# A change to a kernel

A Trainium2 kernel in raw Bass. Each change is traced through the code before it is run; then its result is given, and at the end why.

## The inputs

From the reference program:

~~~python
kernel_name = 'mk_adaln_ffn_d1_seqx_r8_0ed05b'
~~~

The reference program's inputs, by name, type and shape:

~~~text
x: float32 [2, 512, 128]
cond_512: float32 [2, 64]
L0_cond_down_project: float32 [128, 32]
L0_cond_down_gamma: float32 [64, 32]
L0_cond_down_beta: float32 [64, 32]
L0_cond_up_project: float32 [32, 128]
L0_cond_up_gamma: float32 [64, 128]
L0_cond_up_beta: float32 [64, 128]
L0_ffn_gate_W: float32 [8, 128]
L0_ffn_w1_e: float32 [8, 128, 512]
L0_ffn_w3_e: float32 [8, 128, 512]
L0_ffn_w2_e: float32 [8, 512, 128]
L0_ffn_w1_s: float32 [8, 128, 64]
L0_ffn_w3_s: float32 [8, 128, 64]
L0_ffn_w2_s: float32 [8, 64, 128]
~~~

## The kernel

This version passes the check below.

~~~python
from contextlib import ExitStack
import concourse.bass as bass
from concourse import mybir
F32 = mybir.dt.float32
F32R = mybir.dt.float32r
BF16 = mybir.dt.bfloat16
I32 = mybir.dt.int32
U32 = mybir.dt.uint32
ALU = mybir.AluOpType
ACT = mybir.ActivationFunctionType
AX = mybir.AxisListType.X
P = 128
TOPK = 2
RING = 4
AHEAD = 3
RAW = 4
def build(nc, x_cols, params, w13, w2, out, B):
    D, T = x_cols.shape
    S = T // B
    TT = T // P
    TB = S // P
    E = w13.shape[1] - 1
    F = w13.shape[2] // 2
    FC = F // P
    H = 32
    C = 64
    SHARED = E
    UNITS = B * FC
    NT = TOPK * TT + E - 1
    NTP = NT + NT % 2
    PAIRS = TOPK * TT
    ALPHA = 0.5
    GATE_SHARED = ALPHA / E
    MODS = 2 * H + 2 * D
    AT_MODS, AT_COND, AT_DOWN, AT_UP = 0, MODS, MODS + B, MODS + B + H
    AT_GATE = AT_UP + D
    assert D == P and S == F == 512 and UNITS == 8 and NT == 23 and AT_GATE + E == params.shape[1]
    with ExitStack() as ctx:
        def sb(name, shape, dt=F32):
            return ctx.enter_context(nc.sbuf_tensor(name, shape, dt))
        def psum(name, shape, dt=F32):
            return ctx.enter_context(nc.psum_tensor(name, shape, dt))
        def sem(name):
            return ctx.enter_context(nc.semaphore(name))
        x2_rows = nc.dram_tensor("x2_rows", [T, 2 * D], F32R, kind="Internal").ap()
        sum_b = nc.dram_tensor("sum_b", [T + P, D], F32, kind="Internal").ap()
        sums = [out, sum_b]
        raw = sb("raw", [P, RAW, 3 * F])
        w13_hi = sb("w13_hi", [P, E + 1, 2 * F], F32R)
        w13_lo = sb("w13_lo", [P, E + 1, 2 * F], F32R)
        w2_parts = sb("w2_parts", [P, E + 1, FC, 2, D], F32R)
        pr = sb("pr", [P, params.shape[1]])
        xT = sb("xT", [P, T])
        cond_wide = sb("cond_wide", [C, B, P])
        w_down = sb("w_down", [P, B, H])
        w_up = sb("w_up", [H, B, D])
        small = sb("small", [P, T])
        inner = small[0:H]
        yT = small[:, 0:S]
        x2T = sb("x2T", [P, T])
        x2h = sb("x2h", [P, T], F32R)
        x2l = sb("x2l", [P, T], F32R)
        x2_parts = sb("x2_parts", [P, TT, 2, D], F32R)
        ident = sb("ident", [P, P])
        ident_r = sb("ident_r", [P, P], F32R)
        zeros = sb("zeros", [P, D])
        warm = sb("warm", [P, 512], BF16)
        desc = sb("desc", [P, E])
        thresholds = sb("thresholds", [P, TT])
        tile_iota = sb("tile_iota", [P, NTP])
        slot_iota = sb("slot_iota", [P, P])
        token_iota = sb("token_iota", [P, TT])
        dump_row = sb("dump_row", [P, 1])
        before = sb("before", [P, P], BF16)
        ones = sb("ones", [P, P], BF16)
        top = sb("top", [P, TOPK, TT])
        below = sb("below", [P, TOPK, TT, E])
        left = sb("left", [P, TT, E])
        cand = sb("cand", [P, TT, E])
        best = sb("best", [P, TT])
        chosen = sb("chosen", [P, TOPK, TT, E])
        sel = sb("sel", [P, TT, E], BF16)
        exps = sb("exps", [P, TT, E])
        exp_second = sb("exp_second", [P, TT])
        total = sb("total", [P, TT])
        gates = sb("gates", [P, TOPK, TT])
        filled = sb("filled", [P, E, TT])
        base = sb("base", [P, 4, 4 + E])
        place = sb("place", [P, TT, E])
        place_of = sb("place_of", [P, TOPK, TT, E])
        pos_f = sb("pos_f", [P, PAIRS])
        pos = sb("pos", [P, PAIRS], I32)
        in_tile = sb("in_tile", [P, PAIRS], I32)
        tile_at = sb("tile_at", [P, PAIRS], I32)
        hot_slot = x2_parts[:].rearrange("p j k d -> p (j k) d")
        hot_tile = sb("hot_tile", [P, PAIRS, NTP])
        payload = sb("payload", [P, PAIRS, 3], F32R)
        spread = sb("spread", [P, PAIRS, 3, NTP], F32R)
        slot_info = sb("slot_info", [P, 3, NTP])
        passed = sb("passed", [P, NTP, E])
        expert_of = sb("expert_of", [P, NTP])
        empty = sb("empty", [P, NTP])
        src_idx = sb("src_idx", [P, NTP], U32)
        dst_idx = sb("dst_idx", [P, NTP], U32)
        slot_gate = sb("slot_gate", [P, NTP])
        tile_expert = sb("tile_expert", [P, NTP], I32)
        xg = sb("xg", [P, RING, 2 * D], F32R)
        xs = sb("xs", [P, 2, 2, P], F32R)
        silu = sb("silu", [P, 2, F])
        h = sb("h", [P, 2, F])
        hh = sb("hh", [P, 2, F], F32R)
        hl = sb("hl", [P, 2, F], F32R)
        y_main = small[:, S:S + 2 * D].rearrange("p (s d) -> p s d", s=2)
        y = small[:, S + 2 * D:S + 4 * D].rearrange("p (s d) -> p s d", s=2)
        shared_rows = x2T[:].rearrange("p (j d) -> p j d", d=D)
        gu = psum("gu", [P, 4, 512])
        hT = psum("hT", [P, 2, 512])
        y_end = {NT - 2: gu[:, 2 + NT % 2], NT - 1: gu[:, NT % 2]}
        px = psum("px", [P, 512])
        py = psum("py", [P, 512])
        params_in, x_in = sem("params_in"), sem("x_in")
        w13_in = [sem(f"w13_in{r}") for r in range(RAW)]
        w2_in = [sem(f"w2_in{r}") for r in range(RAW)]
        consts, consts_step, warm_ready = sem("consts"), sem("consts_step"), sem("warm_ready")
        hi_done = sem("hi_done")
        lo_vector, lo_pool = sem("lo_vector"), sem("lo_pool")
        cond_ready, mods_done, scaled = sem("cond_ready"), sem("mods_done"), sem("scaled")
        down_ready, up_ready = sem("down_ready"), sem("up_ready")
        inner_done, relu_done, adapted = sem("inner_done"), sem("relu_done"), sem("adapted")
        x2_done, x2h_done, x2l_done = sem("x2_done"), sem("x2h_done"), sem("x2l_done")
        rows_turned, rows_done, x2_stored = sem("rows_turned"), sem("rows_done"), sem("x2_stored")
        step_done, gate_done, slot_done = sem("step_done"), sem("gate_done"), sem("slot_done")
        logits_done, below_done, second_done, exps_done = (
            sem("logits_done"), sem("below_done"), sem("second_done"), sem("exps_done"))
        sel_done, places_done, hot_done, dispatched = (
            sem("sel_done"), sem("places_done"), sem("hot_done"), sem("dispatched"))
        src_ready, dst_ready, experts_ready = sem("src_ready"), sem("dst_ready"), sem("experts_ready")
        g_done, u_done, silu_done, h_done = sem("g_done"), sem("u_done"), sem("silu_done"), sem("h_done")
        hh_done, hl_done = sem("hh_done"), sem("hl_done")
        unit_added = sem("unit_added")
        yT_copied, y_turned, shared_done = sem("yT_copied"), sem("y_turned"), sem("shared_done")
        gathered = [sem(f"gathered{r}") for r in range(RING)]
        scattered = [sem(f"scattered{s}") for s in range(2)]
        xT_done, xs_done, hT_done, y_done, y_main_done, y_out = (
            sem("xT_done"), sem("xs_done"), sem("hT_done"), sem("y_done"), sem("y_main_done"), sem("y_out"))
        sums_set, zeros_set, merged = sem("sums_set"), sem("zeros_set"), sem("merged")
        block = ctx.enter_context(nc.Block())
        def expert_at(n):
            return SHARED if n == 0 else n - 1
        def lo_count(n):
            if n in LO_ON_POOL:
                return lo_pool, 2 * (LO_ON_POOL.index(n) + 1)
            return lo_vector, 2 * sum(m not in LO_ON_POOL for m in range(n + 1))
        def w2_raw(r):
            return raw[:, r, 2 * F:3 * F].rearrange("p (c d) -> p c d", c=FC)
        def tile_loop(eng, first, last, step):
            rounds = (last - first + 1) // RING
            with eng.Fori(0, rounds) as i:
                for k in range(RING):
                    step(RING * i + (first + k), i + (first + k) // RING, (first + k) % RING)
            for t in range(first + RING * rounds, last + 1):
                step(t, t // RING, t % RING)
        @block.sync
        def _(sp):
            sp.dma_start(pr[:], params).then_inc(params_in, 16)
            sp.dma_start(xT[:], x_cols).then_inc(x_in, 16)
            for n in range(E + 1):
                e, r = expert_at(n), n % RAW
                if n >= RAW:
                    split_by, count = lo_count(n - RAW)
                    sp.wait_ge(split_by, count)
                sp.dma_start(raw[:, r, 0:2 * F], w13[:, e]).then_inc(w13_in[r], 16)
                sp.dma_start(raw[:, r, 2 * F:3 * F], w2[:, e]).then_inc(w2_in[r], 16)
                if n == 2:
                    sp.wait_ge(consts, 1)
                    sp.dma_start(out[T:T + P], zeros[:]).then_inc(zeros_set, 16)
                    sp.dma_start(sum_b.rearrange("(a p) d -> p a d", p=P),
                                 zeros[:].unsqueeze(1).to_broadcast([P, TT + 1, D])).then_inc(zeros_set, 16)
                for b in range(B if n == SUMS_AFTER else 0):
                    sp.wait_ge(shared_done, b + 1)
                    sp.dma_start(out[S * b:S * b + S].rearrange("(j p) d -> p j d", p=P),
                                 shared_rows[:, TB * b:TB * b + TB]).then_inc(sums_set, 16)
                for b in range(B if n == STORE_AFTER else 0):
                    sp.wait_ge(rows_done, b + 1)
                    sp.dma_start(x2_rows.rearrange("(j p) d -> p j d", p=P)[:, TB * b:TB * b + TB].bitcast(F32),
                                 x2_parts[:, TB * b:TB * b + TB].rearrange("p j k d -> p j (k d)").bitcast(F32)
                                 ).then_inc(x2_stored, 16)
            sp.wait_ge(sums_set, 16 * B)
            sp.wait_ge(zeros_set, 16 * 2)
            sp.wait_ge(x2_stored, 16 * B)
        @block.gpsimd
        def _(pool):
            nc.gpsimd.memset(warm[:], 0.0).then_inc(warm_ready, 1)
            nc.gpsimd.memset(ident[:], 0.0).then_inc(consts_step, 1)
            nc.gpsimd.memset(before[:], 0.0).then_inc(consts_step, 1)
            nc.gpsimd.memset(ones[:], 1.0).then_inc(consts_step, 1)
            pool.wait_ge(consts_step, 3)
            nc.gpsimd.affine_select(out=ident[:], in_=ident[:], compare_op=ALU.not_equal, fill=1.0,
                                    base=0, pattern=[[-1, P]], channel_multiplier=1).then_inc(consts_step, 1)
            nc.gpsimd.affine_select(out=before[:], in_=before[:], compare_op=ALU.is_ge, fill=1.0,
                                    base=0, pattern=[[-1, P]], channel_multiplier=1).then_inc(consts_step, 1)
            pool.wait_ge(consts_step, 5)
            nc.gpsimd.tensor_copy(ident_r[:], ident[:]).then_inc(consts_step, 1)
            for ap, pattern, start, per_partition in (
                (desc[:], [[-1, E]], E, 0),
                (thresholds[:], [[P, TT]], 0, 0),
                (tile_iota[:], [[1, NTP]], 0, 0),
                (slot_iota[:], [[1, P]], 0, 0),
                (token_iota[:], [[P, TT]], 1, 1),
                (dump_row[:], [[0, 1]], T + 1, 1),
            ):
                nc.gpsimd.iota(ap, pattern=pattern, base=start, channel_multiplier=per_partition,
                               allow_small_or_imprecise_dtypes=True).then_inc(consts_step, 1)
            nc.gpsimd.memset(zeros[:], 0.0).then_inc(consts_step, 1)
            pool.wait_ge(consts_step, 13)
            for k in range(TOPK):
                nc.gpsimd.tensor_copy(payload[:, TT * k:TT * k + TT, 0], token_iota[:]).then_inc(consts_step, 1)
            pool.wait_ge(consts_step, 15)
            nc.gpsimd.memset(thresholds[:, 0:1], -1.0).then_inc(consts, 1)
            def weights_lo(n, part):
                e, r = expert_at(n), n % RAW
                pool.wait_ge(hi_done, 2 * n + part + 1)
                if part == 0:
                    nc.gpsimd.tensor_tensor(w13_lo[:, e], raw[:, r, 0:2 * F], w13_hi[:, e].bitcast(F32),
                                            ALU.subtract).then_inc(lo_pool, 1)
                else:
                    nc.gpsimd.tensor_tensor(w2_parts[:, e, :, 1], w2_raw(r), w2_parts[:, e, :, 0].bitcast(F32),
                                            ALU.subtract).then_inc(lo_pool, 1)
            def unit_lo(u):
                pool.wait_ge(hh_done, u + 1)
                nc.gpsimd.tensor_tensor(hl[:, u % 2], h[:, u % 2], hh[:, u % 2].bitcast(F32),
                                        ALU.subtract).then_inc(hl_done, 1)
            for n in (0, 1):
                weights_lo(n, 0)
                weights_lo(n, 1)
            unit_lo(0)
            unit_lo(1)
            unit_lo(2)
            weights_lo(2, 0)
            unit_lo(3)
            def gather(t):
                if t >= RING:
                    pool.wait_ge(xT_done, t - RING + 1)
                nc.gpsimd.indirect_dma_start(
                    out=xg[:, t % RING], out_offset=None, in_=x2_rows,
                    in_offset=bass.IndirectOffsetOnAxis(ap=src_idx[:, t:t + 1], axis=0),
                ).then_inc(gathered[t % RING], 16)
            def scatter_add(t):
                pool.wait_ge(y_out, t + 1)
                if t >= 2:
                    pool.wait_ge(scattered[t % 2], 16 * (t // 2))
                nc.gpsimd.indirect_dma_start(
                    out=sums[t % 2], out_offset=bass.IndirectOffsetOnAxis(ap=dst_idx[:, t:t + 1], axis=0),
                    in_=y[:, t % 2], in_offset=None, compute_op=ALU.add,
                ).then_inc(scattered[t % 2], 16)
            pool.wait_ge(x2_stored, 16 * B)
            pool.wait_ge(src_ready, 1)
            gather(0)
            gather(1)
            weights_lo(2, 1)
            weights_lo(4, 0)
            gather(2)
            gather(3)
            weights_lo(4, 1)
            for t in range(4, RING + AHEAD - 1):
                gather(t)
            weights_lo(6, 0)
            gather(RING + AHEAD - 1)
            weights_lo(6, 1)
            pool.wait_ge(dst_ready, 1)
            pool.wait_ge(zeros_set, 16 * 2)
            pool.wait_ge(sums_set, 16 * B)
            for t in range(NT):
                if t + RING + AHEAD < NT:
                    gather(t + RING + AHEAD)
                scatter_add(t)
            pool.wait_ge(scattered[0], 16 * ((NT + 1) // 2))
            pool.wait_ge(scattered[1], 16 * (NT // 2))
            pool.dma_start(out[0:T], sum_b[0:T], accum_op=ALU.add,
                           max_dma_last_dim=8192).then_inc(merged, 16)
            pool.wait_ge(merged, 16)
        @block.scalar
        def _(act):
            def weights_hi(n, part):
                e, r = expert_at(n), n % RAW
                if part == 0:
                    act.wait_ge(w13_in[r], 16 * (n // RAW + 1))
                    nc.scalar.activation(w13_hi[:, e], raw[:, r, 0:2 * F], ACT.Copy).then_inc(hi_done, 1)
                else:
                    act.wait_ge(w2_in[r], 16 * (n // RAW + 1))
                    nc.scalar.activation(w2_parts[:, e, :, 0], w2_raw(r), ACT.Copy).then_inc(hi_done, 1)
            def silu_g(n, s):
                act.wait_ge(g_done, n + 1)
                nc.scalar.activation(silu[:, s], gu[:, s], ACT.Silu).then_inc(silu_done, 1)
            def rows_out(b):
                act.wait_ge(rows_turned, b + 1)
                nc.scalar.activation(x2_parts[:, TB * b:TB * b + TB].rearrange("p j k d -> p (j k d)"),
                                     hT[:].rearrange("p k c -> p (k c)"), ACT.Copy).then_inc(rows_done, 1)
            def unit_hi(u):
                act.wait_ge(h_done, u + 1)
                if u >= 2:
                    act.wait_ge(unit_added, u - 1)
                nc.scalar.activation(hh[:, u % 2], h[:, u % 2], ACT.Copy).then_inc(hh_done, 1)
            def shared_out(b):
                act.wait_ge(y_turned, b + 1)
                nc.scalar.activation(shared_rows[:, TB * b:TB * b + TB].rearrange("p j d -> p (j d)"), py[:],
                                     ACT.Copy).then_inc(shared_done, 1)
            weights_hi(0, 0)
            weights_hi(0, 1)
            for b in range(B):
                act.wait_ge(x2_done, b + 1)
                nc.scalar.activation(x2h[:, S * b:S * b + S], x2T[:, S * b:S * b + S], ACT.Copy).then_inc(x2h_done, 1)
            weights_hi(1, 0)
            weights_hi(1, 1)
            act.wait_ge(below_done, 1)
            nc.scalar.activation(exps[:], below[:, 0], ACT.Exp).then_inc(exps_done, 1)
            silu_g(0, 0)
            rows_out(0)
            unit_hi(0)
            silu_g(1, 1)
            rows_out(1)
            for u in range(2, UNITS):
                if u < SILU_FIRST_FROM:
                    unit_hi(u - 1)
                    silu_g(u, u % 2)
                else:
                    silu_g(u, u % 2)
                    if u == UNITS - 1:
                        weights_hi(5, 0)
                    unit_hi(u - 1)
                if u in (2, 3, 4):
                    weights_hi(u, 0)
                    weights_hi(u, 1)
            def split_x(t, s):
                act.wait_ge(xT_done, t + 1)
                nc.scalar.activation(xs[:, s].rearrange("p k q -> p (k q)"), px[:, 0:2 * P],
                                     ACT.Copy).then_inc(xs_done, 1)
            def split_h(t, s):
                act.wait_ge(hT_done, t + 1)
                nc.scalar.activation(hh[:, s], hT[:, s], ACT.Copy).then_inc(hh_done, 1)
            def y_first(t, s, acc=py):
                act.wait_ge(y_done, t + 1)
                nc.scalar.activation(y_main[:, s], acc[:, 0:D], ACT.Copy).then_inc(y_main_done, 1)
            split_x(0, 0)
            unit_hi(UNITS - 1)
            shared_out(0)
            def step(t, turn, r):
                s = r % 2
                silu_g(UNITS + t, s)
                split_x(t + 1, 1 - s)
                if not isinstance(t, int) or t >= 1:
                    split_h(t - 1, 1 - s)
                if not isinstance(t, int) or t >= 2:
                    y_first(t - 2, s)
            for t in range(LOOP_FROM):
                step(t, t // RING, t % RING)
                if t == 1:
                    shared_out(1)
                for n, part in HI_AFTER_TILE.get(t, ()):
                    weights_hi(n, part)
            tile_loop(act, LOOP_FROM, NT - 2, step)
            silu_g(UNITS + NT - 1, (NT - 1) % 2)
            split_h(NT - 2, (NT - 2) % 2)
            y_first(NT - 3, (NT - 3) % 2)
            split_h(NT - 1, (NT - 1) % 2)
            y_first(NT - 2, (NT - 2) % 2, y_end[NT - 2])
            y_first(NT - 1, (NT - 1) % 2, y_end[NT - 1])
        @block.vector
        def _(dve):
            tt, ts, stt = nc.vector.tensor_tensor, nc.vector.tensor_scalar, nc.vector.scalar_tensor_tensor
            reduce = nc.vector.tensor_reduce
            steps, gate_steps, slot_steps = [0], [0], [0]
            def gate_step(ins):
                gate_steps[0] += 1
                ins.then_inc(gate_done, 1)
            def slot_step(ins):
                slot_steps[0] += 1
                ins.then_inc(slot_done, 1)
            def step_on(ins, wait=True):
                steps[0] += 1
                ins.then_inc(step_done, 1)
                if wait:
                    dve.wait_ge(step_done, steps[0])
            def wide(a):
                return a.unsqueeze(2).to_broadcast([P, TT, E])
            def weights_lo(n, part):
                e, r = expert_at(n), n % RAW
                dve.wait_ge(hi_done, 2 * n + part + 1)
                if part == 0:
                    tt(w13_lo[:, e], raw[:, r, 0:2 * F], w13_hi[:, e].bitcast(F32), ALU.subtract).then_inc(lo_vector, 1)
                else:
                    tt(w2_parts[:, e, :, 1], w2_raw(r), w2_parts[:, e, :, 0].bitcast(F32),
                       ALU.subtract).then_inc(lo_vector, 1)
            def unit_mix(u):
                dve.wait_ge(u_done, u + 1)
                dve.wait_ge(silu_done, u + 1)
                if u >= 2:
                    dve.wait_ge(hl_done, u - 1)
                stt(h[:, u % 2], silu[:, u % 2], GATE_SHARED, gu[:, 2 + u % 2], ALU.mult, ALU.mult).then_inc(h_done, 1)
            def unit_lo(u):
                dve.wait_ge(hh_done, u + 1)
                dve.wait_ge(hl_done, u)
                tt(hl[:, u % 2], h[:, u % 2], hh[:, u % 2].bitcast(F32), ALU.subtract).then_inc(hl_done, 1)
            def yT_out(b):
                dve.wait_ge(unit_added, FC * (b + 1))
                if b:
                    dve.wait_ge(y_turned, b)
                tt(yT, hT[:, b], xT[:, S * b:S * b + S], ALU.add).then_inc(yT_copied, 1)
            dve.wait_ge(params_in, 16)
            nc.vector.tensor_copy(cond_wide[:], pr[0:C, AT_COND:AT_COND + B].unsqueeze(2).to_broadcast([C, B, P])
                                  ).then_inc(cond_ready, 1)
            dve.wait_ge(mods_done, 1)
            tt(w_down[:], gu[:, 2:4, 0:H], pr[:, AT_DOWN:AT_DOWN + H].unsqueeze(1).to_broadcast([P, B, H]),
               ALU.mult).then_inc(scaled, 1)
            step_on(nc.vector.memset(base[:], 0.0), wait=False)
            dve.wait_ge(scaled, 1)
            tt(w_down[:], w_down[:], gu[:, 2:4, H:2 * H], ALU.add).then_inc(down_ready, 1)
            dve.wait_ge(mods_done, 2)
            tt(w_up[:], gu[0:H, 0:2, 2 * H:2 * H + D], pr[0:H, AT_UP:AT_UP + D].unsqueeze(1).to_broadcast([H, B, D]),
               ALU.mult).then_inc(scaled, 1)
            dve.wait_ge(scaled, 2)
            tt(w_up[:], w_up[:], gu[0:H, 0:2, 2 * H + D:2 * H + 2 * D], ALU.add).then_inc(up_ready, 1)
            for b in range(B):
                dve.wait_ge(inner_done, b + 1)
                ts(inner[:, S * b:S * b + S], gu[0:H, 2 + b], 0.0, None, ALU.max).then_inc(relu_done, 1)
            dve.wait_ge(x_in, 16)
            for b in range(B):
                dve.wait_ge(adapted, b + 1)
                tt(x2T[:, S * b:S * b + S], hT[:, b], xT[:, S * b:S * b + S], ALU.add).then_inc(x2_done, 1)
            for b in range(B):
                dve.wait_ge(x2h_done, b + 1)
                tt(x2l[:, S * b:S * b + S], x2T[:, S * b:S * b + S], x2h[:, S * b:S * b + S].bitcast(F32),
                   ALU.subtract).then_inc(x2l_done, 1)
            dve.wait_ge(consts, 1)
            desc_w = desc[:].unsqueeze(1).to_broadcast([P, TT, E])
            def pick(k, logits, signal):
                step_on(reduce(top[:, k], logits, AX, ALU.max))
                tt(below[:, k], logits, wide(top[:, k]), ALU.subtract).then_inc(signal, 1)
                dve.wait_ge(signal, 1)
                step_on(stt(cand[:], below[:, k], 0.0, desc_w, ALU.is_equal, ALU.mult))
                step_on(reduce(best[:], cand[:], AX, ALU.max))
                step_on(tt(chosen[:, k], cand[:], wide(best[:]), ALU.is_equal))
            dve.wait_ge(logits_done, 1)
            pick(0, px[:, 0:TT * E].rearrange("p (j e) -> p j e", e=E), below_done)
            step_on(stt(left[:], chosen[:, 0], -1e30, below[:, 0], ALU.mult, ALU.add))
            pick(1, left[:], second_done)
            tt(sel[:], chosen[:, 0], chosen[:, 1], ALU.add).then_inc(sel_done, 1)
            unit_mix(0)
            dve.wait_ge(exps_done, 1)
            gate_step(reduce(total[:], exps[:], AX, ALU.add))
            gate_step(tt(left[:], exps[:], chosen[:, 1], ALU.mult))
            dve.wait_ge(places_done, 1)
            slot_step(tt(filled[:], px[:, TT * E:TT * E + E].unsqueeze(2).to_broadcast([P, E, TT]),
                         thresholds[:].unsqueeze(1).to_broadcast([P, E, TT]), ALU.is_gt))
            dve.wait_ge(gate_done, gate_steps[0])
            gate_step(nc.vector.reciprocal(total[:], total[:]))
            gate_step(reduce(exp_second[:], left[:], AX, ALU.add))
            dve.wait_ge(slot_done, slot_steps[0])
            slot_step(reduce(base[:, 0, 4:], filled[:], AX, ALU.add))
            dve.wait_ge(gate_done, gate_steps[0])
            gate_step(ts(gates[:, 0], total[:], 1.0 - ALPHA, None, ALU.mult))
            dve.wait_ge(slot_done, slot_steps[0])
            slot_step(tt(base[:, 1, 4:], base[:, 0, 4:], base[:, 0, 3:3 + E], ALU.add))
            gate_step(stt(gates[:, 1], total[:], 1.0 - ALPHA, exp_second[:], ALU.mult, ALU.mult))
            dve.wait_ge(slot_done, slot_steps[0])
            slot_step(tt(base[:, 2, 4:], base[:, 1, 4:], base[:, 1, 2:2 + E], ALU.add))
            dve.wait_ge(gate_done, gate_steps[0])
            flat_gates = gates[:].rearrange("p k j -> p (k j)")
            gate_step(nc.vector.tensor_copy(payload[:, :, 1], flat_gates))
            dve.wait_ge(slot_done, slot_steps[0])
            slot_step(tt(base[:, 3, 4:], base[:, 2, 4:], base[:, 2, 0:E], ALU.add))
            dve.wait_ge(gate_done, gate_steps[0])
            gate_step(tt(payload[:, :, 2], flat_gates, payload[:, :, 1].bitcast(F32), ALU.subtract))
            dve.wait_ge(slot_done, slot_steps[0])
            slot_step(stt(place[:], base[:, 3, 3:3 + E].unsqueeze(1).to_broadcast([P, TT, E]), float(P),
                          px[:, 0:TT * E].rearrange("p (j e) -> p j e", e=E), ALU.mult, ALU.add))
            unit_mix(1)
            dve.wait_ge(slot_done, slot_steps[0])
            slot_step(tt(place_of[:], chosen[:], place[:].unsqueeze(1).to_broadcast([P, TOPK, TT, E]), ALU.mult))
            dve.wait_ge(slot_done, slot_steps[0])
            slot_step(reduce(pos_f[:], place_of[:].rearrange("p k j e -> p (k j) e"), AX, ALU.add))
            dve.wait_ge(slot_done, slot_steps[0])
            slot_step(nc.vector.tensor_copy(pos[:], pos_f[:]))
            dve.wait_ge(slot_done, slot_steps[0])
            slot_step(ts(tile_at[:], pos[:], P.bit_length() - 1, None, ALU.logical_shift_right))
            slot_step(ts(in_tile[:], pos[:], P - 1, None, ALU.bitwise_and))
            dve.wait_ge(slot_done, slot_steps[0])
            slot_step(tt(hot_tile[:], tile_at[:].unsqueeze(2).to_broadcast([P, PAIRS, NTP]),
                         tile_iota[:].unsqueeze(1).to_broadcast([P, PAIRS, NTP]), ALU.is_equal))
            unit_mix(2)
            dve.wait_ge(gate_done, gate_steps[0])
            dve.wait_ge(slot_done, slot_steps[0])
            slot_step(tt(spread[:], hot_tile[:].unsqueeze(2).to_broadcast([P, PAIRS, 3, NTP]),
                         payload[:].bitcast(F32).unsqueeze(3).to_broadcast([P, PAIRS, 3, NTP]), ALU.mult))
            dve.wait_ge(x2_stored, 16 * B)
            for k in range(TOPK):
                tt(hot_slot[:, TT * k:TT * k + TT], in_tile[:, TT * k:TT * k + TT].unsqueeze(2).to_broadcast([P, TT, P]),
                   slot_iota[:].unsqueeze(1).to_broadcast([P, TT, P]), ALU.is_equal).then_inc(hot_done, 1)
                if k == 0:
                    unit_mix(3)
            step_on(tt(passed[:], tile_iota[:].unsqueeze(2).to_broadcast([P, NTP, E]),
                       base[:, 3, 4:].unsqueeze(1).to_broadcast([P, NTP, E]), ALU.is_ge))
            step_on(reduce(expert_of[:], passed[:], AX, ALU.add))
            ts(tile_expert[:], expert_of[:], float(E - 1), None, ALU.min).then_inc(experts_ready, 1)
            unit_mix(4)
            dve.wait_ge(dispatched, 1)
            step_on(nc.vector.tensor_copy(slot_info[:], px[:, 0:3 * NTP].rearrange("p (c t) -> p c t", c=3)))
            ts(src_idx[:], slot_info[:, 0], -1.0, 0.0, ALU.add, ALU.max).then_inc(src_ready, 1)
            step_on(tt(slot_gate[:], slot_info[:, 1], slot_info[:, 2], ALU.add), wait=False)
            step_on(ts(empty[:], slot_info[:, 0], 0.0, dump_row[:, 0:1], ALU.is_equal, ALU.mult))
            stt(dst_idx[:], slot_info[:, 0], -1.0, empty[:], ALU.add, ALU.add).then_inc(dst_ready, 1)
            for u in range(5, UNITS):
                unit_mix(u)
                unit_lo(u - 1)
                if u == YT_AFTER:
                    yT_out(0)
            unit_lo(UNITS - 1)
            def mix(t, s):
                dve.wait_ge(u_done, UNITS + t + 1)
                dve.wait_ge(silu_done, UNITS + t + 1)
                stt(h[:, s], silu[:, s], slot_gate[:, bass.ds(t, 1)], gu[:, 2 + s], ALU.mult,
                    ALU.mult).then_inc(h_done, 1)
            def split_h(t, s):
                dve.wait_ge(hh_done, UNITS + t + 1)
                tt(hl[:, s], hT[:, s], hh[:, s].bitcast(F32), ALU.subtract).then_inc(hl_done, 1)
            def y_rows(t, s, sent, acc=py):
                dve.wait_ge(y_main_done, t + 1)
                if sent is not None:
                    dve.wait_ge(scattered[s], 16 * sent)
                tt(y[:, s], y_main[:, s], acc[:, D:2 * D], ALU.add).then_inc(y_out, 1)
            def step(t, turn, r):
                s = r % 2
                mix(t, s)
                if not isinstance(t, int) or t >= 1:
                    split_h(t - 1, 1 - s)
                if not isinstance(t, int) or t >= 4:
                    y_rows(t - 2, s, RING // 2 * turn + r // 2 - 1)
                elif t >= 2:
                    y_rows(t - 2, s, None)
            for t in range(LOOP_FROM):
                step(t, t // RING, t % RING)
                for n, part in LO_AFTER_TILE.get(t, ()):
                    weights_lo(n, part)
                if t == 0:
                    yT_out(1)
            tile_loop(dve, LOOP_FROM, NT - 1, step)
            split_h(NT - 1, (NT - 1) % 2)
            y_rows(NT - 2, (NT - 2) % 2, (NT - 2) // 2, y_end[NT - 2])
            y_rows(NT - 1, (NT - 1) % 2, (NT - 1) // 2, y_end[NT - 1])
        @block.tensor
        def _(pe):
            mm = nc.tensor.matmul
            def busy(count):
                for _ in range(count):
                    mm(py[:], warm[:, 0:P], warm[:], start=True, stop=True)
            pe.wait_ge(warm_ready, 1)
            busy(WARM)
            pe.wait_ge(cond_ready, 1)
            for bank, part in ((2, slice(0, 2 * H)), (0, slice(2 * H, MODS))):
                for b in range(B):
                    i = mm(gu[:, bank + b, part], cond_wide[:, b], pr[0:C, part], start=True, stop=True)
                i.then_inc(mods_done, 1)
                busy(WARM_MODS)
            pe.wait_ge(x_in, 16)
            pe.wait_ge(down_ready, 1)
            for b in range(B):
                mm(gu[0:H, 2 + b], w_down[:, b], xT[:, S * b:S * b + S], start=True, stop=True).then_inc(inner_done, 1)
            pe.wait_ge(up_ready, 1)
            for b in range(B):
                pe.wait_ge(relu_done, b + 1)
                mm(hT[:, b], w_up[:, b], inner[:, S * b:S * b + S], start=True, stop=True).then_inc(adapted, 1)
            for j in range(TT):
                if j % TB == 0:
                    busy(WARM_LOGITS)
                pe.wait_ge(x2_done, j // TB + 1)
                i = mm(px[:, E * j:E * j + E], x2T[:, P * j:P * j + P], pr[:, AT_GATE:AT_GATE + E],
                       start=True, stop=True)
            i.then_inc(logits_done, 1)
            def unit1(u):
                b, c, s = u // FC, u % FC, u % 2
                pe.wait_ge(x2l_done, b + 1)
                if u >= 2:
                    pe.wait_ge(h_done, u - 1)
                tokens = slice(S * b, S * b + S)
                for part, done in ((0, g_done), (1, u_done)):
                    cols = slice(F * part + P * c, F * part + P * c + P)
                    acc = gu[:, 2 * part + s]
                    mm(acc, w13_hi[:, SHARED, cols], x2h[:, tokens], start=True, stop=False)
                    mm(acc, w13_hi[:, SHARED, cols], x2l[:, tokens], start=False, stop=False)
                    mm(acc, w13_lo[:, SHARED, cols], x2h[:, tokens], start=False, stop=True).then_inc(done, 1)
            def unit2(u):
                b, c, s = u // FC, u % FC, u % 2
                pe.wait_ge(hl_done, u + 1)
                hi, lo = w2_parts[:, SHARED, c, 0], w2_parts[:, SHARED, c, 1]
                mm(hT[:, b], hi, hh[:, s], start=(c == 0), stop=False)
                mm(hT[:, b], lo, hh[:, s], start=False, stop=False)
                mm(hT[:, b], hi, hl[:, s], start=False, stop=(c == FC - 1)).then_inc(unit_added, 1)
            def turn_y(b):
                pe.wait_ge(yT_copied, b + 1)
                if b:
                    pe.wait_ge(shared_done, b)
                for j in range(TB):
                    i = nc.tensor.transpose(py[:, P * j:P * j + P], yT[:, P * j:P * j + P], ident[:])
                i.then_inc(y_turned, 1)
            def turn_rows(b):
                pe.wait_ge(x2l_done, b + 1)
                if b:
                    pe.wait_ge(rows_done, b)
                for j in range(TB):
                    for k, part in enumerate((x2h, x2l)):
                        i = nc.tensor.transpose(
                            hT[:, j // 2, 256 * (j % 2) + P * k:256 * (j % 2) + P * k + P].bitcast(F32R),
                            part[:, S * b + P * j:S * b + P * j + P], ident_r[:])
                i.then_inc(rows_turned, 1)
            pe.wait_ge(consts, 1)
            split_by, count = lo_count(0)
            pe.wait_ge(split_by, count)
            turn_rows(0)
            unit1(0)
            pe.wait_ge(sel_done, 1)
            places = px[:, 0:TT * E].rearrange("p (j e) -> p j e", e=E)
            mm(places, before[:], sel[:], start=True, stop=False)
            for by in range(1, TT):
                mm(places[:, by:], ones[:], sel[:, 0:TT - by], start=False, stop=(by == TT - 1))
            for j in range(TT):
                i = mm(px[:, TT * E:TT * E + E], ones[:], sel[:, j], start=(j == 0), stop=(j == TT - 1))
            i.then_inc(places_done, 1)
            turn_rows(1)
            unit1(1)
            unit1(2)
            pe.wait_ge(rows_done, B)
            unit2(0)
            unit1(3)
            unit2(1)
            unit1(4)
            unit2(2)
            for n in range(PAIRS):
                pe.wait_ge(hot_done, n // TT + 1)
                i = mm(px[:, 0:3 * NTP], hot_slot[:, n], spread[:, n].rearrange("p c t -> p (c t)"),
                       start=(n == 0), stop=(n == PAIRS - 1))
                if n == TT - 1:
                    unit1(5)
            i.then_inc(dispatched, 1)
            unit2(3)
            unit1(6)
            unit1(7)
            unit2(4)
            def transpose_x(t, turn, r):
                pe.wait_ge(gathered[r], 16 * (turn + 1))
                for k in range(2):
                    i = nc.tensor.transpose(px[:, P * k:P * k + P].bitcast(F32R), xg[:, r, P * k:P * k + P], ident_r[:])
                i.then_inc(xT_done, 1)
            expert = [pe.alloc_register(f"expert{r}") for r in range(RING)]
            def load_expert(t, r):
                pe.reg_load(expert[r], tile_expert[0:1, bass.ds(t, 1)])
            def layer1(t, r, load=True):
                e, s = pe.snap(expert[r], min_val=0, max_val=E), r % 2
                pe.wait_ge(xs_done, t + 1)
                for part, done in ((0, g_done), (1, u_done)):
                    if part and load:
                        load_expert(t + 1, (r + 1) % RING)
                    acc = gu[:, 2 * part + s]
                    cols = slice(part * F, part * F + F)
                    mm(acc, xs[:, s, 0], w13_hi[:, bass.ds(e, 1), cols], start=True, stop=False)
                    mm(acc, xs[:, s, 0], w13_lo[:, bass.ds(e, 1), cols], start=False, stop=False)
                    mm(acc, xs[:, s, 1], w13_hi[:, bass.ds(e, 1), cols], start=False, stop=True).then_inc(done, 1)
            def transpose_h(t, s):
                pe.wait_ge(h_done, UNITS + t + 1)
                for c in range(FC):
                    i = nc.tensor.transpose(hT[:, s, P * c:P * c + P], h[:, s, P * c:P * c + P], ident[:])
                i.then_inc(hT_done, 1)
            def layer2(t, r, first=False, acc=py):
                e, s = pe.snap(expert[r], min_val=0, max_val=E), r % 2
                pe.wait_ge(hl_done, UNITS + t + 1)
                if first:
                    pe.wait_ge(shared_done, B)
                elif acc is py:
                    pe.wait_ge(y_out, t)
                for c in range(FC):
                    f = slice(P * c, P * c + P)
                    mm(acc[:, 0:2 * D], hh[:, s, f],
                       w2_parts[:, bass.ds(e, 1), c].rearrange("p e k d -> p (e k d)"), start=(c == 0), stop=False)
                    i = mm(acc[:, 0:D], hl[:, s, f],
                           w2_parts[:, bass.ds(e, 1), c, 0].rearrange("p e d -> p (e d)"),
                           start=False, stop=(c == FC - 1))
                i.then_inc(y_done, 1)
            def step(t, turn, r):
                layer1(t, r)
                if not isinstance(t, int) or t >= 1:
                    transpose_x(t + 1, turn + (r + 1) // RING, (r + 1) % RING)
                    transpose_h(t - 1, (r + 1) % 2)
                if not isinstance(t, int) or t >= 2:
                    layer2(t - 2, (r + 2) % RING, first=isinstance(t, int) and t == 2)
            pe.wait_ge(src_ready, 1)
            transpose_x(0, 0, 0)
            unit2(5)
            turn_y(0)
            pe.wait_ge(experts_ready, 1)
            load_expert(0, 0)
            pe.wait_ge(h_done, UNITS - 1)
            for t in range(LOOP_FROM):
                split_by, count = lo_count(t)
                pe.wait_ge(split_by, count)
                split_by, count = lo_count(t + 1)
                pe.wait_ge(split_by, count - 1)
                step(t, t // RING, t % RING)
                if t == 0:
                    transpose_x(1, 0, 1)
                    unit2(UNITS - 2)
                    unit2(UNITS - 1)
                    pe.wait_ge(h_done, UNITS)
                if t == 1:
                    turn_y(1)
            split_by, count = lo_count(E)
            pe.wait_ge(split_by, count)
            tile_loop(pe, LOOP_FROM, NT - 2, step)
            layer1(NT - 1, (NT - 1) % RING, load=False)
            transpose_h(NT - 2, (NT - 2) % 2)
            layer2(NT - 3, (NT - 3) % RING)
            transpose_h(NT - 1, (NT - 1) % 2)
            layer2(NT - 2, (NT - 2) % RING, acc=y_end[NT - 2])
            layer2(NT - 1, (NT - 1) % RING, acc=y_end[NT - 1])
WARM, WARM_MODS, WARM_LOGITS = 9, 1, 1
STORE_AFTER, SUMS_AFTER = 4, 7
YT_AFTER = 6
SILU_FIRST_FROM = 6
LOOP_FROM = 8
LO_ON_POOL = (0, 1, 2, 4, 6)
HI_AFTER_TILE = {0: ((5, 1), (6, 0)), 1: ((6, 1),), 2: ((7, 0),), 3: ((7, 1),), 4: ((8, 0),), 5: ((8, 1),)}
LO_AFTER_TILE = {0: ((3, 0), (3, 1)), 1: ((5, 0),), 2: ((5, 1),), 3: ((7, 0),), 4: ((7, 1),), 5: ((8, 0),), 6: ((8, 1),)}
def kernel(**inputs):
    import numpy as np
    import concourse.bacc as bacc
    from concourse.bass_utils import run_bass_kernel_spmd
    given = {k: np.asarray(v) for k, v in inputs.items()}
    x = given["x"]
    B, S, D = x.shape
    E, _, F = given["L0_ffn_w1_e"].shape
    w1_s, w3_s, w2_s = (given["L0_ffn_" + n] for n in ("w1_s", "w3_s", "w2_s"))
    w1 = np.concatenate([given["L0_ffn_w1_e"].transpose(1, 0, 2), w1_s.transpose(1, 0, 2).reshape(D, 1, F)], axis=1)
    w3 = np.concatenate([given["L0_ffn_w3_e"].transpose(1, 0, 2), w3_s.transpose(1, 0, 2).reshape(D, 1, F)], axis=1)
    w2 = np.concatenate([given["L0_ffn_w2_e"], w2_s.reshape(1, F, D)], axis=0)
    small = [np.concatenate([given["L0_cond_" + n] for n in ("down_gamma", "down_beta", "up_gamma", "up_beta")], axis=1),
             given["cond_512"].T, given["L0_cond_down_project"], given["L0_cond_up_project"], given["L0_ffn_gate_W"].T]
    params = np.concatenate([np.pad(a, ((0, 128 - a.shape[0]), (0, 0))) for a in small], axis=1)
    laid = {
        "x_cols": x.reshape(B * S, D).T,
        "params": params,
        "w13": np.concatenate([w1, w3], axis=2),
        "w2": w2.reshape(E + 1, F // 128, 128, D).transpose(2, 0, 1, 3).reshape(128, E + 1, F // 128 * D),
    }
    nc = bacc.Bacc("TRN2", target_bir_lowering=False, num_devices=1)
    arrays, args = {}, []
    for name, a in laid.items():
        a = np.ascontiguousarray(a)
        arrays["in_" + name] = a
        args.append(nc.dram_tensor("in_" + name, a.shape, mybir.dt.from_np(a.dtype), kind="ExternalInput").ap())
    args.append(nc.dram_tensor("out_0", (B * S + 128, D), F32, kind="ExternalOutput").ap())
    build(nc, *args, B)
    result = run_bass_kernel_spmd(nc, [arrays], core_ids=[0]).results[0]["out_0"]
    return result[:B * S].reshape(B, S, D)
~~~

## The check

Each version is built for the chip and then run in the instruction-level simulator with its race detector on. The run must end, and the outputs must be finite and agree with the reference within bounds. A version can fail by a data race, a semaphore race, a deadlock, NaN or inf, wrong values, a read of memory that it has not written, or a refusal by the build. The simulator fills memory that was never written with NaN and refuses most reads of bytes that still belong to an earlier tile. The race detector takes semaphore waits and drains, with what follows from them, as order. Queue order serves between TensorE's matmuls and transposes, except in the row-tile case below; on another engine it does not order a compute instruction's write after an earlier compute instruction's read, whatever the distance. It also counts as data races, when nothing orders them, two engines on one PSUM bank and 32-partition quadrant, reads included; two matmuls from different row tiles of one tiling mode into one bank and quadrant; and two Pool instructions in which different Q7 cores both read or both write the same 16 partitions, the cores being counted from each operand's start partition. A wait on an engine's compute instruction covers its earlier compute instructions. Most reads of SBUF or PSUM bytes last written under another tensor's name are refused, padding included.

## Change 1, to the kernel above

~~~diff
--- before.py
+++ after.py
@@ -144,6 +144,7 @@
         xT_done, xs_done, hT_done, y_done, y_main_done, y_out = (
             sem("xT_done"), sem("xs_done"), sem("hT_done"), sem("y_done"), sem("y_main_done"), sem("y_out"))
         sums_set, zeros_set, merged = sem("sums_set"), sem("zeros_set"), sem("merged")
+        HALVES = (slice(0, F // 2), slice(F // 2, F))
         block = ctx.enter_context(nc.Block())
         def expert_at(n):
             return SHARED if n == 0 else n - 1
@@ -335,9 +336,9 @@
                 act.wait_ge(xT_done, t + 1)
                 nc.scalar.activation(xs[:, s].rearrange("p k q -> p (k q)"), px[:, 0:2 * P],
                                      ACT.Copy).then_inc(xs_done, 1)
-            def split_h(t, s):
-                act.wait_ge(hT_done, t + 1)
-                nc.scalar.activation(hh[:, s], hT[:, s], ACT.Copy).then_inc(hh_done, 1)
+            def split_h(t, s, half=0, cols=slice(0, F)):
+                act.wait_ge(hT_done, t + 1 + half)
+                nc.scalar.activation(hh[:, s, cols], hT[:, s, cols], ACT.Copy).then_inc(hh_done, 1)
             def y_first(t, s, acc=py):
                 act.wait_ge(y_done, t + 1)
                 nc.scalar.activation(y_main[:, s], acc[:, 0:D], ACT.Copy).then_inc(y_main_done, 1)
@@ -362,7 +363,8 @@
             silu_g(UNITS + NT - 1, (NT - 1) % 2)
             split_h(NT - 2, (NT - 2) % 2)
             y_first(NT - 3, (NT - 3) % 2)
-            split_h(NT - 1, (NT - 1) % 2)
+            for half, cols in enumerate(HALVES):
+                split_h(NT - 1, (NT - 1) % 2, half, cols)
             y_first(NT - 2, (NT - 2) % 2, y_end[NT - 2])
             y_first(NT - 1, (NT - 1) % 2, y_end[NT - 1])
         @block.vector
@@ -520,9 +522,9 @@
                 dve.wait_ge(silu_done, UNITS + t + 1)
                 stt(h[:, s], silu[:, s], slot_gate[:, bass.ds(t, 1)], gu[:, 2 + s], ALU.mult,
                     ALU.mult).then_inc(h_done, 1)
-            def split_h(t, s):
-                dve.wait_ge(hh_done, UNITS + t + 1)
-                tt(hl[:, s], hT[:, s], hh[:, s].bitcast(F32), ALU.subtract).then_inc(hl_done, 1)
+            def split_h(t, s, half=0, cols=slice(0, F)):
+                dve.wait_ge(hh_done, UNITS + t + 1 + half)
+                tt(hl[:, s, cols], hT[:, s, cols], hh[:, s, cols].bitcast(F32), ALU.subtract).then_inc(hl_done, 1)
             def y_rows(t, s, sent, acc=py):
                 dve.wait_ge(y_main_done, t + 1)
                 if sent is not None:
@@ -544,7 +546,8 @@
                 if t == 0:
                     yT_out(1)
             tile_loop(dve, LOOP_FROM, NT - 1, step)
-            split_h(NT - 1, (NT - 1) % 2)
+            for half, cols in enumerate(HALVES):
+                split_h(NT - 1, (NT - 1) % 2, half, cols)
             y_rows(NT - 2, (NT - 2) % 2, (NT - 2) // 2, y_end[NT - 2])
             y_rows(NT - 1, (NT - 1) % 2, (NT - 1) // 2, y_end[NT - 1])
         @block.tensor
@@ -664,12 +667,14 @@
                     mm(acc, xs[:, s, 0], w13_hi[:, bass.ds(e, 1), cols], start=True, stop=False)
                     mm(acc, xs[:, s, 0], w13_lo[:, bass.ds(e, 1), cols], start=False, stop=False)
                     mm(acc, xs[:, s, 1], w13_hi[:, bass.ds(e, 1), cols], start=False, stop=True).then_inc(done, 1)
-            def transpose_h(t, s):
+            def transpose_h(t, s, halves=False):
                 pe.wait_ge(h_done, UNITS + t + 1)
                 for c in range(FC):
                     i = nc.tensor.transpose(hT[:, s, P * c:P * c + P], h[:, s, P * c:P * c + P], ident[:])
+                    if halves and c == FC // 2 - 1:
+                        i.then_inc(hT_done, 1)
                 i.then_inc(hT_done, 1)
-            def layer2(t, r, first=False, acc=py):
+            def layer2(t, r, first=False, acc=py, halves=False):
                 e, s = pe.snap(expert[r], min_val=0, max_val=E), r % 2
                 pe.wait_ge(hl_done, UNITS + t + 1)
                 if first:
@@ -677,6 +682,8 @@
                 elif acc is py:
                     pe.wait_ge(y_out, t)
                 for c in range(FC):
+                    if halves and c == FC // 2:
+                        pe.wait_ge(hl_done, UNITS + t + 2)
                     f = slice(P * c, P * c + P)
                     mm(acc[:, 0:2 * D], hh[:, s, f],
                        w2_parts[:, bass.ds(e, 1), c].rearrange("p e k d -> p (e k d)"), start=(c == 0), stop=False)
@@ -717,9 +724,9 @@
             layer1(NT - 1, (NT - 1) % RING, load=False)
             transpose_h(NT - 2, (NT - 2) % 2)
             layer2(NT - 3, (NT - 3) % RING)
-            transpose_h(NT - 1, (NT - 1) % 2)
+            transpose_h(NT - 1, (NT - 1) % 2, halves=True)
             layer2(NT - 2, (NT - 2) % RING, acc=y_end[NT - 2])
-            layer2(NT - 1, (NT - 1) % RING, acc=y_end[NT - 1])
+            layer2(NT - 1, (NT - 1) % RING, acc=y_end[NT - 1], halves=True)
 WARM, WARM_MODS, WARM_LOGITS = 9, 1, 1
 STORE_AFTER, SUMS_AFTER = 4, 7
 YT_AFTER = 6
~~~

### Trace

1. Hunks in order.
 - `HALVES = (slice(0, F // 2), slice(F // 2, F))`: column ranges 0:256 and 256:512 with F = 512.
 - ScalarE `split_h` gains `half` and `cols`: it touches `hT[:, s, cols]` (PSUM), `hh`, `hT_done` and `hh_done`.
 - The ScalarE tail runs `split_h(NT - 1, ...)` twice, once per half.
 - VectorE `split_h` gains the same arguments: it touches `hl`, `hT`, `hh`, `hh_done` and `hl_done`.
 - The VectorE tail runs it twice.
 - TensorE `transpose_h` gains `halves`, with an extra `hT_done` increment after c = 1.
 - TensorE `layer2` gains `halves`, with an extra wait on `hl_done` before c = 2.
 - The TensorE tail passes `halves=True` for tile NT - 1 = 22 in both calls.

2. Names and build legality. `HALVES` is set in `build` before the block functions that read it. The earlier calls `split_h(t - 1, 1 - s)` take the defaults `half=0, cols=slice(0, F)`, so they give the same access pattern and the same wait as before, also with a loop-register `t`. The new operands are fp32 PSUM reads of 256 columns and SBUF writes of 256 columns, starting at byte 0 or 1024, which is element-aligned. In `transpose_h`, `i` at c = 1 gets one increment and is then rebound; the final `i` is c = 3. No instruction carries two increments. Nothing here is refused.

3. Semaphore counts: do the totals still meet?
 - `hT_done`: one increment per tile for t = 0..21 gives 22. Tile 22 adds 23 after c = 1 and 24 after c = 3. ScalarE waits for `t + 1 + half`, which is 23 and then 24.
 - `hh_done`: the 8 shared units and tiles 0..21 give 30. Tile 22 gives 31 and 32. VectorE waits for `UNITS + t + 1 + half`, which is 31 and 32.
 - `hl_done`: 30 after tile 21, then 31 and 32. `layer2(22)` waits for 31 at entry and 32 before c = 2.
 - Each wait is fed by its own producer in queue order, so no count falls short.

4. Can the tail deadlock? TensorE queue: `layer1(22)`, `transpose_h(21)`, `layer2(20)`, `transpose_h(22)`, `layer2(21)`, `layer2(22)`. `transpose_h(22)` waits for `h_done` at 31, which is `mix(22, 0)` on VectorE, in the last trip of the loop's tail, and that needs `u_done` and `silu_done` of tile 22 only. ScalarE order is `silu_g(30)`, `split_h(21)`, `y_first(20)`, two halves of 22, `y_first(21)`, `y_first(22)`. VectorE does its two halves after `step(22)`, then `y_rows(21)`. No entry waits on a later entry of its own queue through another engine. The chain ends.

5. Bank layout. `hT = psum("hT", [P, 2, 512])` in fp32 makes each `hT[:, s]` 512 × 4 = 2048 bytes per partition. One bank is 2 KiB, and `gu` before it is 4 × 2 KiB, so each slot is one whole bank. Tile 22 has s = 0. Its four transposes write columns 0:128, 128:256, 256:384 and 384:512 of bank `hT[:, 0]`, on all 128 partitions. Both halves therefore lie in one bank and in all four quadrants.

6. Question: what orders ScalarE's first half against transposes c = 2 and c = 3?
 - ScalarE: `act.wait_ge(hT_done, t + 1 + half)` with t = 22, half = 0 is `hT_done >= 23`.
 - TensorE: c = 1 carries the increment to 23. A wait on that covers c = 0 and c = 1, not the two transposes issued after it.
 - The loop over c contains no wait, so TensorE goes on writing `hT[:, 0, 256:512]` while ScalarE is free to run `activation(hh[:, 0, 0:256], hT[:, 0, 0:256], ...)`.
 - Does any other wait cover it? Before that instruction ScalarE has waited for `hT_done` 22, `y_done` 21 and `g_done` 31; all of these come from TensorE instructions ahead of `transpose_h(22)`. On the other side, TensorE's last wait before c = 2 is `h_done` 31, which comes from `mix(22, 0)` on VectorE and says nothing of ScalarE's tail read.
 So neither direction is ordered. The bytes are disjoint, but the bank and quadrants are the same. The Trainium skill's PSUM page says that a TensorE write against a ScalarE read in one bank and quadrant collides even at disjoint columns, and that PSUM must be guarded by bank and quadrant rather than by address. The check counts this as a data race.

7. Question: do the two readers also meet? VectorE's half 0 waits for `hh_done >= 31` and then reads `hT[:, 0, 0:256]`. ScalarE's half 1 waits for `hT_done >= 24` and then reads `hT[:, 0, 256:512]`. ScalarE's half 1 comes after its half 0 but waits for nothing from VectorE; VectorE's half 0 does not wait for `hh_done` 32. Two engines read one bank unordered, and reads count as well. In addition VectorE's half 0 is unordered with transposes c = 2 and c = 3, since `hh_done` 31 carries only what preceded `hT_done` 23.

8. Before the change: `split_h(22)` waited for `hT_done` 23, which was then incremented by c = 3, and VectorE waited for the one whole ScalarE copy. Those two orders are the ones that the split takes away.

9. The remaining accesses. `layer2(22)` reads `hh[:, 0, 0:256]` and `hl[:, 0, 0:256]` for c = 0, 1 after `hl_done` 31, while the second halves write columns 256:512 of SBUF; those ranges are disjoint, and the wait for 32 precedes c = 2. The halves overwrite `hh` and `hl` of tile 20, last read by `layer2(20)`, which stands ahead of `transpose_h(22)` on TensorE; `hT_done` 23 covers it. The accumulator `gu[:, 1]` (23 % 2 = 1) is untouched by the split. These places hold.

10. Weighing. The values would come out right if no collision were modelled, counts agree, nothing deadlocks and the build accepts the code. The unordered pairs on bank `hT[:, 0]` exist on every schedule, because no semaphore edge joins them. The first to be met is the ScalarE read of half 0 against transposes c = 2 and c = 3; the ScalarE and VectorE read pair follows. The forecast is a data race of the PSUM bank kind.

Verdict before the run: it fails with a data race (chance of passing: 3 in 100).

### Result

The version failed with a data race.

~~~text
PsumBankConflict: PSUM bank conflict (core 0): Activation READ(hT) and the earlier PE WRITE(hT) both use PSUM bank 4, partitions 0-31, and nothing orders them: the earlier instruction is PE instruction #601 and engine Activation is only synchronized with PE instructions through #599.
Prior Instruction I-2220 :  PE Matmult out=[dt.float32@hT_set+384:[[1024, 128], [1, 128]]] in=[dt.float32@ident_set:[[128, 128], [1, 128]], dt.float32@h_set+384:[[1024, 128], [1, 128]]] start_tensor_calc=True stop_tensor_calc=True is_transpose=True tile_size=(128, 128) tile_position=(0, 0)  update:S[hT_done]++1
Current Instruction I-592 : ACT Activation wait:S[hT_done]>=23 out=[dt.float32r@hh_set:[[1024, 128], [1, 256]]] in=[dt.float32@hT_set:[[1024, 128], [1, 256]], 0, 1, 0] func=ActivationFunctionType.Copy  update:S[hh_done]++1
~~~

## Trying a fix

Step 6 found it: PE #601, at `hT_set+384`, is transpose c = 3; `hT_done>=23` orders Activation I-592 only through #599, c = 1. Both use bank 4. Step 7's reader pair needs the same cure: the second half in another bank, here the idle `px`.

~~~diff
--- before.py
+++ after.py
@@ -339,5 +339,6 @@
             def split_h(t, s, half=0, cols=slice(0, F)):
                 act.wait_ge(hT_done, t + 1 + half)
-                nc.scalar.activation(hh[:, s, cols], hT[:, s, cols], ACT.Copy).then_inc(hh_done, 1)
+                src = px[:, cols] if half else hT[:, s, cols]
+                nc.scalar.activation(hh[:, s, cols], src, ACT.Copy).then_inc(hh_done, 1)
             def y_first(t, s, acc=py):
                 act.wait_ge(y_done, t + 1)
@@ -525,5 +526,6 @@
             def split_h(t, s, half=0, cols=slice(0, F)):
                 dve.wait_ge(hh_done, UNITS + t + 1 + half)
-                tt(hl[:, s, cols], hT[:, s, cols], hh[:, s, cols].bitcast(F32), ALU.subtract).then_inc(hl_done, 1)
+                src = px[:, cols] if half else hT[:, s, cols]
+                tt(hl[:, s, cols], src, hh[:, s, cols].bitcast(F32), ALU.subtract).then_inc(hl_done, 1)
             def y_rows(t, s, sent, acc=py):
                 dve.wait_ge(y_main_done, t + 1)
@@ -671,5 +673,7 @@
                 pe.wait_ge(h_done, UNITS + t + 1)
                 for c in range(FC):
-                    i = nc.tensor.transpose(hT[:, s, P * c:P * c + P], h[:, s, P * c:P * c + P], ident[:])
+                    f = slice(P * c, P * c + P)
+                    dst = px[:, f] if halves and c >= FC // 2 else hT[:, s, f]
+                    i = nc.tensor.transpose(dst, h[:, s, f], ident[:])
                     if halves and c == FC // 2 - 1:
                         i.then_inc(hT_done, 1)
~~~

The first half stays in `hT[:, 0]`, and the second lies wholly in `px`, so each bank passes from TensorE to ScalarE to VectorE through the existing waits. The new risk is reuse of `px`: its last reader is `split_x(22)`, and `layer1(22)` waits for `xs_done` 23 before `transpose_h(22)`. All counts and space totals stay as they were. A fault hidden elsewhere in the tail remains possible but looks unlikely. Chance of passing: 94 in 100.

The patched version passed the check.

The run confirms the patch as a whole: with c = 2 and c = 3 in `px`, the check finds no unordered pair on one bank and quadrant. No run tested the three hunks alone, and the patched version was not run on a chip. The patch cures the fault by separating the banks, adds no wait and keeps both halves of the change; it gives up only `px` as an idle bank at the tail.

## Why change 1 failed

The rule is the check's own: two engines on one PSUM bank and quadrant need an order, reads included. Before the change the increment on the last transpose and one whole ScalarE copy gave it.

By the Trainium skill's PSUM page, such an overlap raises an error, disjoint columns included, and mostly returns wrong data. A run on a chip would meet this whenever the two accesses overlap in time (not run).

The trace in hindsight. The forecast was right, and steps 5 and 6 decided it; their bank layout and counts hold. The message confirms the c = 3 pair; the c = 2 pair and VectorE's half 0 read against both transposes were not run alone. The read pair of step 7, ScalarE's half 1 read beside VectorE's half 0 read, no longer shares a bank in the patched version: half 1 is read from `px`, half 0 from `hT[:, 0]`.

To carry over. When a PSUM hand-off between engines is split by columns, check whether the parts lie in one bank and quadrant: any two engines there still need an order, at disjoint columns and for two reads as well.
